# In-order attention: the two layer norms' inverse standard deviations computed on the Scalar engine as exp(-0.5 ln(var + eps)), with the waits around them

A Trainium2 kernel in raw Bass, reviewed for correctness before it was run.

## The reference

~~~python
import numpy as np
import jax
import jax.numpy as jnp
def _softmax(x, axis=-1):
    return jax.nn.softmax(x, axis=axis)
def _gelu(x):
    return jax.nn.gelu(x, approximate=True)
def _silu(x):
    return jax.nn.silu(x)
def _sigmoid(x):
    return jax.nn.sigmoid(x)
def _layernorm(x, axis=-1, eps=1e-05):
    m = jnp.mean(x, axis=axis, keepdims=True)
    v = jnp.var(x, axis=axis, keepdims=True)
    return (x - m) / jnp.sqrt(v + eps)
def _scatter_add(tgt, idx, src, axis=0):
    return tgt.at[idx].add(src)
def _segment_sum(src, seg, n):
    return jax.ops.segment_sum(src, seg, n)
kernel_name = 'mk_gnn_resnorm_d2_gnn_r8_756aa2'
def setup_inputs(seed: int=0):
    np.random.seed(seed)
    _w = jnp.asarray
    def _rec_inputs():
        import jax
        import jax.numpy as jnp
        _gk = jax.random.key(seed)
        x = -0.0001126 + 1 * jax.random.normal(jax.random.fold_in(_gk, 1), (12500, 256), jnp.float32)
        _s = jax.random.randint(jax.random.fold_in(_gk, 2), (100000,), 0, 12500, jnp.int32)
        _d = jax.random.randint(jax.random.fold_in(_gk, 3), (100000,), 0, 12500, jnp.int32)
        _loop = jnp.arange(12500, dtype=jnp.int32)
        src = jnp.concatenate([_s, _d, _loop])
        dst = jnp.concatenate([_d, _s, _loop])
        _o = jnp.argsort(dst, stable=True)
        src = src[_o]
        dst = dst[_o]
        edge_attr_4 = 0.00117183 + 1.0004 * jax.random.normal(jax.random.fold_in(_gk, 12), (212500, 4), jnp.float32)
        edge_attr_8 = -0.000615933 + 0.999959 * jax.random.normal(jax.random.fold_in(_gk, 13), (212500, 8), jnp.float32)
        node_vec1 = jax.random.uniform(jax.random.fold_in(_gk, 15), (12500, 1), jnp.float32, 0.0, 1)
        return (x, src, dst, edge_attr_4, edge_attr_8, node_vec1)
    x, src, dst, edge_attr_4, edge_attr_8, node_vec1 = _rec_inputs()
    def _L0_gnn_setup():
        import jax, jax.numpy as jnp
        import numpy as np
        import math
        N = 3750
        E = 75000
        MUL = 64
        NES = 8
        FCN = 64
        NUM_NEIGHBORS = 20.0
        SILU_NORM = 1.679
        INV_SQRT3 = 1.0 / math.sqrt(3.0)
        def _split(x):
            return (x[:, :MUL], x[:, MUL:].reshape(-1, MUL, 3))
        key = jax.random.key(seed)
        ks = jax.random.split(key, 16)
        inp = {'node_input': jax.random.normal(ks[0], (N, 4 * MUL), jnp.float32), 'node_attr': jnp.ones((N, 1), jnp.float32), 'edge_src': jax.random.randint(ks[1], (E,), 0, N), 'edge_dst': jax.random.randint(ks[2], (E,), 0, N), 'edge_attr': jax.random.normal(ks[3], (E, 4), jnp.float32), 'edge_scalars': jax.random.normal(ks[4], (E, NES), jnp.float32), 'sc_w0': jax.random.normal(ks[5], (MUL, MUL), jnp.float32), 'sc_w1': jax.random.normal(ks[6], (MUL, MUL), jnp.float32), 'lin1_w0': jax.random.normal(ks[7], (MUL, MUL), jnp.float32), 'lin1_w1': jax.random.normal(ks[8], (MUL, MUL), jnp.float32), 'fc_w1': jax.random.normal(ks[9], (NES, FCN), jnp.float32), 'fc_w2': jax.random.normal(ks[10], (FCN, 4 * MUL), jnp.float32), 'lin2_w00': jax.random.normal(ks[11], (MUL, MUL), jnp.float32), 'lin2_w01': jax.random.normal(ks[12], (MUL, MUL), jnp.float32), 'lin2_w10': jax.random.normal(ks[13], (MUL, MUL), jnp.float32), 'lin2_w11': jax.random.normal(ks[14], (MUL, MUL), jnp.float32)}
        return inp
    _L0_gnn_all = _L0_gnn_setup()
    _L0_gnn_in = {k: v for k, v in _L0_gnn_all.items() if k in ('sc_w0', 'sc_w1', 'lin1_w0', 'lin1_w1', 'fc_w1', 'fc_w2', 'lin2_w00', 'lin2_w01', 'lin2_w10', 'lin2_w11')}
    del _L0_gnn_all
    def _L1_gnn_setup():
        import jax, jax.numpy as jnp
        import numpy as np
        N_NODES = 6250
        N_EDGES = 100000
        IN_CH = 256
        HEADS = 8
        HEAD_DIM = 32
        NEG_SLOPE = 0.2
        LN_EPS = 1e-05
        SOFTMAX_EPS = 1e-16
        key = jax.random.key(seed)
        k1, k2, k3, k4 = jax.random.split(key, 4)
        x = jax.random.normal(k1, (N_NODES, IN_CH), dtype=jnp.float32)
        edge_index = jax.random.randint(k2, (2, N_EDGES), 0, N_NODES, dtype=jnp.int64)
        lin_w = jax.random.normal(k3, (IN_CH, HEADS * HEAD_DIM), dtype=jnp.float32) * (1.0 / np.sqrt(IN_CH))
        att = jax.random.normal(k4, (HEADS, 2 * HEAD_DIM), dtype=jnp.float32) * 0.1
        ln_w = jnp.ones((HEADS * HEAD_DIM,), dtype=jnp.float32)
        ln_b = jnp.zeros((HEADS * HEAD_DIM,), dtype=jnp.float32)
        return {'x': x, 'edge_index': edge_index, 'lin_w': lin_w, 'att': att, 'ln_w': ln_w, 'ln_b': ln_b}
    _L1_gnn_all = _L1_gnn_setup()
    _L1_gnn_in = {k: v for k, v in _L1_gnn_all.items() if k in ('lin_w', 'att', 'ln_w', 'ln_b')}
    del _L1_gnn_all
    return {'x': x, 'src': src, 'dst': dst, 'edge_attr_4': edge_attr_4, 'edge_attr_8': edge_attr_8, 'node_vec1': node_vec1, 'L0_gnn_sc_w0': _L0_gnn_in['sc_w0'], 'L0_gnn_sc_w1': _L0_gnn_in['sc_w1'], 'L0_gnn_lin1_w0': _L0_gnn_in['lin1_w0'], 'L0_gnn_lin1_w1': _L0_gnn_in['lin1_w1'], 'L0_gnn_fc_w1': _L0_gnn_in['fc_w1'], 'L0_gnn_fc_w2': _L0_gnn_in['fc_w2'], 'L0_gnn_lin2_w00': _L0_gnn_in['lin2_w00'], 'L0_gnn_lin2_w01': _L0_gnn_in['lin2_w01'], 'L0_gnn_lin2_w10': _L0_gnn_in['lin2_w10'], 'L0_gnn_lin2_w11': _L0_gnn_in['lin2_w11'], 'L1_gnn_lin_w': _L1_gnn_in['lin_w'], 'L1_gnn_att': _L1_gnn_in['att'], 'L1_gnn_ln_w': _L1_gnn_in['ln_w'], 'L1_gnn_ln_b': _L1_gnn_in['ln_b']}
def reference(x, src, dst, edge_attr_4, edge_attr_8, node_vec1, L0_gnn_sc_w0, L0_gnn_sc_w1, L0_gnn_lin1_w0, L0_gnn_lin1_w1, L0_gnn_fc_w1, L0_gnn_fc_w2, L0_gnn_lin2_w00, L0_gnn_lin2_w01, L0_gnn_lin2_w10, L0_gnn_lin2_w11, L1_gnn_lin_w, L1_gnn_att, L1_gnn_ln_w, L1_gnn_ln_b):
    import jax
    import jax.numpy as jnp
    def _L0_gnn_ref(node_input, node_attr, edge_src, edge_dst, edge_attr, edge_scalars, sc_w0, sc_w1, lin1_w0, lin1_w1, fc_w1, fc_w2, lin2_w00, lin2_w01, lin2_w10, lin2_w11):
        import jax, jax.numpy as jnp
        import numpy as np
        import math
        N = 3750
        E = 75000
        MUL = 64
        NES = 8
        FCN = 64
        NUM_NEIGHBORS = 20.0
        SILU_NORM = 1.679
        INV_SQRT3 = 1.0 / math.sqrt(3.0)
        def _split(x):
            return (x[:, :MUL], x[:, MUL:].reshape(-1, MUL, 3))
        n = node_input.shape[0]
        inv_mul = 1.0 / math.sqrt(MUL)
        x0, x1 = _split(node_input)
        a = node_attr
        s0 = x0 @ sc_w0 * a * inv_mul
        s1 = jnp.einsum('nuc,uv->nvc', x1, sc_w1) * a[:, :, None] * inv_mul
        y0 = x0 @ lin1_w0 * a * inv_mul
        y1 = jnp.einsum('nuc,uv->nvc', x1, lin1_w1) * a[:, :, None] * inv_mul
        h = jax.nn.silu(edge_scalars @ fc_w1 * (1.0 / math.sqrt(NES))) * SILU_NORM
        w = h @ fc_w2 * (1.0 / math.sqrt(FCN))
        w_a, w_b, w_c, w_d = (w[:, :MUL], w[:, MUL:2 * MUL], w[:, 2 * MUL:3 * MUL], w[:, 3 * MUL:])
        xg0 = y0[edge_src]
        xg1 = y1[edge_src]
        ea0 = edge_attr[:, :1]
        ea1 = edge_attr[:, 1:4]
        mid0 = w_a * xg0 * ea0
        mid1 = w_b * jnp.einsum('euc,ec->eu', xg1, ea1) * INV_SQRT3
        mid2 = (w_c * xg0)[:, :, None] * ea1[:, None, :]
        mid3 = (w_d * ea0)[:, :, None] * xg1
        mids = jnp.concatenate([mid0, mid1, mid2.reshape(-1, 3 * MUL), mid3.reshape(-1, 3 * MUL)], axis=1)
        agg = jax.ops.segment_sum(mids, edge_dst, num_segments=n)
        agg = agg * (1.0 / math.sqrt(NUM_NEIGHBORS))
        z0a = agg[:, :MUL]
        z0b = agg[:, MUL:2 * MUL]
        z1a = agg[:, 2 * MUL:5 * MUL].reshape(n, MUL, 3)
        z1b = agg[:, 5 * MUL:].reshape(n, MUL, 3)
        inv2 = 1.0 / math.sqrt(2 * MUL)
        o0 = (z0a @ lin2_w00 + z0b @ lin2_w01) * a * inv2
        o1 = (jnp.einsum('nuc,uv->nvc', z1a, lin2_w10) + jnp.einsum('nuc,uv->nvc', z1b, lin2_w11)) * a[:, :, None] * inv2
        c_s = math.sin(math.pi / 8.0)
        c_x = math.cos(math.pi / 8.0)
        out0 = c_s * s0 + c_x * o0
        out1 = c_s * s1 + c_x * o1
        return jnp.concatenate([out0, out1.reshape(n, 3 * MUL)], axis=1)
    def _L1_gnn_ref(x, edge_index, lin_w, att, ln_w, ln_b):
        import jax, jax.numpy as jnp
        import numpy as np
        N_NODES = 6250
        N_EDGES = 100000
        IN_CH = 256
        HEADS = 8
        HEAD_DIM = 32
        NEG_SLOPE = 0.2
        LN_EPS = 1e-05
        SOFTMAX_EPS = 1e-16
        N = x.shape[0]
        src, dst = (edge_index[0], edge_index[1])
        xp = (x @ lin_w).reshape(N, HEADS, HEAD_DIM)
        att_i, att_j = (att[:, :HEAD_DIM], att[:, HEAD_DIM:])
        a_i = jnp.einsum('nhc,hc->nh', xp, att_i)
        a_j = jnp.einsum('nhc,hc->nh', xp, att_j)
        alpha = a_i[dst] + a_j[src]
        alpha = jnp.where(alpha >= 0, alpha, NEG_SLOPE * alpha)
        amax = jax.ops.segment_max(alpha, dst, num_segments=N)
        amax = jnp.where(jnp.isfinite(amax), amax, 0.0)
        ex = jnp.exp(alpha - amax[dst])
        denom = jax.ops.segment_sum(ex, dst, num_segments=N)
        alpha = ex / (denom[dst] + SOFTMAX_EPS)
        msg = xp[src] * alpha[:, :, None]
        out = jax.ops.segment_sum(msg, dst, num_segments=N)
        out = out.reshape(N, HEADS * HEAD_DIM)
        mu = out.mean(axis=-1, keepdims=True)
        var = ((out - mu) ** 2).mean(axis=-1, keepdims=True)
        out = (out - mu) * jax.lax.rsqrt(var + LN_EPS) * ln_w + ln_b
        out = jax.nn.elu(out)
        return out + x
    edge_index = jnp.stack([src, dst])
    x = _layernorm(x + _L0_gnn_ref(x, node_vec1, src, dst, edge_attr_4, edge_attr_8, L0_gnn_sc_w0, L0_gnn_sc_w1, L0_gnn_lin1_w0, L0_gnn_lin1_w1, L0_gnn_fc_w1, L0_gnn_fc_w2, L0_gnn_lin2_w00, L0_gnn_lin2_w01, L0_gnn_lin2_w10, L0_gnn_lin2_w11), axis=-1)
    x = _layernorm(x + _L1_gnn_ref(x, edge_index, L1_gnn_lin_w, L1_gnn_att, L1_gnn_ln_w, L1_gnn_ln_b), axis=-1)
    return x
_drawn_inputs = setup_inputs
def setup_inputs(seed=0):
    import zlib
    import numpy as np
    out = dict(_drawn_inputs(seed))
    spreads = {'L1_gnn_ln_w': (1.0, 0.2), 'L1_gnn_ln_b': (0.0, 0.1)}
    factors = {}
    for name, (base, spread) in spreads.items():
        noise = np.random.default_rng([zlib.crc32(name.encode()), seed]).standard_normal(out[name].shape)
        drawn = base * np.exp(spread * noise) if base else spread * noise
        out[name] = jnp.asarray(drawn.astype(out[name].dtype))
    for name, factor in factors.items():
        out[name] = (out[name] * factor).astype(out[name].dtype)
    return out
~~~

## The kernel before

This version passed the check below.

Parts that the change does not touch are left out, as marked.

~~~python
import math
from contextlib import ExitStack
import concourse.bass as bass
from concourse import mybir
from concourse.alu_op_type import AluOpType as ALU
F32 = mybir.dt.float32
I32 = mybir.dt.int32
ACT = mybir.ActivationFunctionType
AX = mybir.AxisListType.X
P = 128
NODES = 12500
EDGES = 212500
FEAT = 256
MUL = 64
SCALARS = 8
HEADS = 8
HEAD_DIM = FEAT // HEADS
BATCH = 7
BATCHES = 2 * math.ceil(NODES / P / BATCH / 2)
NODE_TILES = BATCHES * BATCH
NODES_PAD = NODE_TILES * P
TILES = 14
HALF = TILES // 2
GROUP = TILES * P
GROUPS = 2 * math.ceil(EDGES / GROUP / 2)
EDGES_PAD = GROUPS * GROUP
PER_ROW = EDGES_PAD // P
WINDOW = 128
TABLE = NODES_PAD + WINDOW
ROUNDS = math.ceil(NODES_PAD / WINDOW)
ROUND_BLOCK = 14
BANKS = 4
AHEAD = 3
TURN = 4
SUB_TURN = 3
RUN = 3
SUB = RUN * P
ROWS = 32
GROUP_SUBS = 4
SUB_TILES = GROUP_SUBS * RUN
SUB_GROUPS = math.ceil(EDGES / (GROUP_SUBS * SUB))
SUBS = SUB_GROUPS * GROUP_SUBS
FULL_SUBS = math.ceil(EDGES / SUB)
TURN_SUBS = SUB_TURN * GROUP_SUBS
SUB_TURNS = math.ceil(SUB_GROUPS / SUB_TURN)
NODE_PAIR = 2 * P
NODE_PAIRS = NODES_PAD // NODE_PAIR
LOOP_PAIRS = SUB_TURNS - 2
TAIL_PAIRS = NODE_PAIRS - LOOP_PAIRS
SUM_WIDE = 10 * MUL
SUB_META = 6 * GROUP_SUBS * RUN
ATT_GROUPS = math.ceil(EDGES / GROUP)
HIDDEN_AT, COPY_AT, ADD_AT = 7, 1, 4
NEG = -1e30
SILU_NORM = 1.679
LN_EPS = 1e-5
SOFTMAX_EPS = 1e-16
NEG_SLOPE = 0.2
C_S = math.sin(math.pi / 8.0)
C_X = math.cos(math.pi / 8.0)
CONV_SCALE = C_X / math.sqrt(20.0) / math.sqrt(2 * MUL)
SELF_SCALE = C_S / math.sqrt(MUL)
# ... lines 63 to 82 left out
class Phase:
# ... lines 84 to 92 left out
    def sb(self, name, shape, dt=F32):
        return self.stack.enter_context(self.nc.sbuf_tensor(f"{self.name}_{name}", shape, dt))
    def ps(self, name, shape, dt=F32):
        return self.stack.enter_context(self.nc.psum_tensor(f"{self.name}_{name}", shape, dt))
    def sem(self, name):
        owner = self if self.kept is None else self.kept
        s = owner.stack.enter_context(self.nc.semaphore(f"{self.name}_{name}"))
# ... lines 100 to 115 left out
def project_sources(nc, io, c, y, att):
    DEEP = 4
    with Phase(nc, "lin1") as ph:
# ... lines 119 to 129 left out
        NODE_WEIGHTS = 14 + 2 * HEADS
# ... lines 131 to 141 left out
        with nc.Block(no_gpsimd_drain=True) as block:
# ... lines 143 to 169 left out
            def _(dve):
                nc.vector.memset(w[:], 0.0).then_inc(zeroed, 1)
                nc.vector.memset(c["one_row"][:], 1.0).then_inc(made, 1)
                nc.vector.memset(c["ln_eps"][:], LN_EPS).then_inc(made, 1)
                dve.wait_ge(loaded, 96)
                nc.vector.memset(c["first_dst"][:, 0:1], 0).then_inc(made, 1)
# ... lines 176 to 297 left out
            def _(act):
                act.wait_ge(factored, 1)
                for s in range(BATCHES):
                    if s >= DEEP:
                        act.wait_ge(y_out[s % DEEP], 16 * (s // DEEP))
                    for k in range(BATCH):
                        act.wait_ge(product, BATCH * s + k + 1)
                        nc.scalar.activation(yb[:, s % DEEP, k], acc[k][:, 0:FEAT], ACT.Copy,
                                             scale=c["factor8"][:, BATCH * s + k:BATCH * s + k + 1]).then_inc(scaled, 1)
                act.wait_ge(att_w_done, 1)
                nc.scalar.activation(c["w_proj"][:, :, FEAT:],
# ... lines 309 to 369 left out
def convolve_edges(nc, io, c, y, sums):
    with Phase(nc, "conv") as ph:
# ... lines 372 to 409 left out
        with Phase(nc, "conv_r") as rs:
# ... lines 411 to 418 left out
            def one_round():
                place()
                with nc.Block() as block:
# ... lines 422 to 514 left out
                    def _(act):
                        def silu(g, b, first):
# ... lines 517 to 521 left out
                            for q in range(2):
                                a = nc.scalar.activation(flat[:, q * half:(q + 1) * half], psum_h[q][:, 0:half],
                                                         ACT.Silu, scale=1.0 / math.sqrt(SCALARS))
                            a.then_inc(silu_done, 1)
                        def copy_out(g, b, first):
# ... lines 527 to 530 left out
                        def pair(i, first, last):
                            if first:
                                silu(0, 0, True)
                            for b in range(2):
                                g = 2 * i + b
                                for k in range(TILES):
# ... lines 537 to 542 left out
                                    nc.scalar.activation(mids[:, s, 0:4], raw[:, s, 0:4], ACT.Copy,
                                                         scale=ea[:, b, 4 * k:4 * k + 1]).then_inc(ad_done, 1)
                            if last:
                                copy_out(GROUPS - 1, 1, False)
# ... lines 547 to 619 left out
def convolve_in_order(nc, io, c, y, sums, x1, xpa, att, kept):
    PAIRS = SUB_TILES // 2
    HALF_PAIRS = PAIRS // 2
    DEPTH = SUB_TILES
    LEAD = 10
    with Phase(nc, "sub", kept) as ph:
# ... lines 626 to 649 left out
        stats = ph.sb("stats", [P, 2, 6])
        mean_var = ph.sb("mean_var", [P, 2, 2])
        std = ph.sb("std", [P, 2])
        rstd = ph.sb("rstd", [P, 2])
        out = ph.sb("out", [P, 2, 2, FEAT])
        out_t = ph.sb("out_t", [P, 2, 2, P])
# ... lines 656 to 679 left out
        stat_done, aggr_done = ph.sem("stat_done"), ph.sem("aggr_done")
        std_done, rstd_done, out_done = ph.sem("std_done"), ph.sem("rstd_done"), ph.sem("out_done")
        t_done, t_copied, p_done, p_copied = ph.sem("t_done"), ph.sem("t_copied"), ph.sem("p_done"), ph.sem("p_copied")
        pair_xt_dram = io["pair_x_t"].rearrange("(c f) n -> f c n", c=2)
        LAST_SUBS = FULL_SUBS - GROUP_SUBS * (SUB_GROUPS - 1)
        LAST_TILES = LAST_SUBS * RUN
# ... lines 686 to 701 left out
        with nc.Block(no_gpsimd_drain=True) as block:
# ... lines 703 to 977 left out
            def _(act):
                def silu(g, b, q, early):
# ... lines 980 to 982 left out
                    nc.scalar.activation(ht[:, b, q * HALF_PAIRS:(q + 1) * HALF_PAIRS].rearrange("f u p -> f (u p)"),
                                         psum_h[:, 0:HALF_PAIRS * P], ACT.Silu, scale=1.0 / math.sqrt(SCALARS))\
                        .then_inc(silu_done, 1)
                def copy_out(g, b, i, s):
# ... lines 987 to 993 left out
                def take_sums(n, j, bank, first):
# ... lines 995 to 997 left out
                    nc.scalar.activation(rows_t[:, j].rearrange("p q n -> p (q n)"), bank[:], ACT.Copy)\
                        .then_inc(turned_copied, 1)
                def root(n):
                    act.wait_ge(aggr_done, n + 1)
                    nc.scalar.activation(std[:], mean_var[:, :, 1], ACT.Sqrt, bias=c["ln_eps"][:]).then_inc(std_done, 1)
                def take_normed(n, bank, first):
                    act.wait_ge(t_done, n + 1)
# ... lines 1005 to 1015 left out
                def turn(i):
# ... lines 1017 to 1021 left out
                    for b in range(SUB_TURN):
# ... lines 1023 to 1044 left out
                        if b == 2 and sums_pair(i):
                            root(i - 1)
                in_subs(act, turn)
                for e in range(TAIL_PAIRS + 1):
# ... lines 1049 to 1056 left out
                    if e < TAIL_PAIRS:
                        root(tail[e][0])
                    if e + 1 < TAIL_PAIRS:
                        for j in range(2):
                            take_sums(tail[e + 1][0], j, psum_w[:, j], False)
            @block.vector
            def _(dve):
# ... lines 1064 to 1140 left out
                def moments(n):
# ... lines 1142 to 1145 left out
                    for j in range(2):
                        last = nc.vector.bn_aggr(mean_var[:, j], stats[:, j])
                    last.then_inc(aggr_done, 1)
                def normalise(n, buf, past, first):
                    dve.wait_ge(std_done, n + 1)
                    nc.vector.reciprocal(rstd[:], std[:]).then_inc(rstd_done, 1)
                    if past is not None:
                        dve.wait_ge(x1_out[buf], 16 * past)
                    if not first:
                        dve.wait_ge(t_done, n)
                    dve.wait_ge(rstd_done, n + 1)
                    for j in range(2):
                        last = nc.vector.tensor_scalar(out[:, buf, j], pre[:, j], mean_var[:, j, 0:1], rstd[:, j:j + 1],
                                                       ALU.subtract, ALU.mult)
                    last.then_inc(out_done, 1)
# ... lines 1161 to 1202 left out
def end_convolution(nc, io, c, sums, x1, xpa, att, chunks, kept=None):
    loads = 3
    OUT_AT = 5
    TURN = OUT_AT + 1
    TURNED = 4
    PAIR = 2 * BATCH
    with Phase(nc, f"mid{chunks}", kept) as ph:
# ... lines 1210 to 1224 left out
        stats = ph.sb("stats", [P, 2, BATCH, 6])
        mean_var = ph.sb("mean_var", [P, 2, BATCH, 2])
        std = ph.sb("std", [P, 2, BATCH])
        rstd = ph.sb("rstd", [P, 2, BATCH])
        out = ph.sb("out", [P, 2, BATCH, FEAT])
        out_t = ph.sb("out_t", [P, 2, 2, P])
# ... lines 1231 to 1243 left out
        stat_done, aggr_done = ph.sem("stat_done"), ph.sem("aggr_done")
        std_done, rstd_done, out_done = ph.sem("std_done"), ph.sem("rstd_done"), ph.sem("out_done")
        t_done, t_copied, p_done, p_copied = ph.sem("t_done"), ph.sem("t_copied"), ph.sem("p_done"), ph.sem("p_copied")
        att_done = ph.sem("att_done")
# ... lines 1248 to 1301 left out
        with nc.Block(no_gpsimd_drain=chunks == 5) as block:
# ... lines 1303 to 1397 left out
            def _(act):
                def pair(i, first, last):
                    def step(t, n, exists):
# ... lines 1401 to 1405 left out
                        if exists(4):
                            b, j = place_of(n - 4)
                            act.wait_ge(aggr_done, t - 3)
                            nc.scalar.activation(std[:, b, j:j + 1], mean_var[:, b, j, 1:2], ACT.Sqrt,
                                                 bias=c["ln_eps"][:]).then_inc(std_done, 1)
                        if exists(TURN):
                            r = (n - TURN) % 2
# ... lines 1413 to 1429 left out
            def _(dve):
                def fold(b, j, i, n, free):
                    if j == 0:
                        dve.wait_ge(x_in[b], 16 * loads * (i + 1))
                    if free:
                        dve.wait_ge(s_turned, PAIR * i + BATCH * b + j - 1)
                    f = fold_rows[:, n % 2]
# ... lines 1437 to 1439 left out
                def pair(i, first, last):
                    if chunks == 5 and first:
                        fold(0, 0, 0, 0, False)
                    def step(t, n, exists):
# ... lines 1444 to 1461 left out
                        if exists(3):
                            b, j = place_of(n - 3)
                            wait_alone(dve, stat_done, t - 2)
                            nc.vector.bn_aggr(mean_var[:, b, j], stats[:, b, j]).then_inc(aggr_done, 1)
                        if exists(OUT_AT):
                            b, j = place_of(n - OUT_AT)
                            dve.wait_ge(std_done, t - OUT_AT + 1)
                            nc.vector.reciprocal(rstd[:, b, j:j + 1], std[:, b, j:j + 1]).then_inc(rstd_done, 1)
                            dve.wait_ge(rstd_done, t - OUT_AT + 1)
                            if exists(OUT_AT + PAIR):
                                if j == 0:
                                    dve.wait_ge(stored[b], 16 * (i + (n - OUT_AT) // PAIR))
                                dve.wait_ge(t_done, t - OUT_AT - PAIR + 1)
                            nc.vector.tensor_scalar(out[:, b, j], pre[:, b, j], mean_var[:, b, j, 0:1],
                                                    rstd[:, b, j:j + 1], ALU.subtract, ALU.mult).then_inc(out_done, 1)
                    steps(i, first, last, step)
                in_pairs(dve, BATCHES, pair, 2)
# ... lines 1479 to 1616 left out
def attend_edges(nc, io, c, xpa, att, scores, sums):
    with Phase(nc, "att") as ph:
# ... lines 1619 to 1640 left out
        def one_round():
            place()
            with nc.Block() as block:
# ... lines 1644 to 1724 left out
                def _(act):
# ... lines 1726 to 1733 left out
                    def exponent(g, b, i, first):
# ... lines 1735 to 1737 left out
                        if not first:
                            act.wait_ge(agg_done, TILES * (g - 1))
                        nc.scalar.activation(xg[:, b, :, FEAT:], below[:], ACT.Exp).then_inc(prob_done, 1)
                    def copy_out(g, b, first):
                        act.wait_ge(agg_done, TILES * (g + 1))
# ... lines 1743 to 1809 left out
def attend_in_order(nc, io, c, xpa, att, x1, out_dram, kept):
    LINE = TILES + 2
    WIDE = FEAT + HEADS
    QUARTS = math.ceil(TILES / 4)
    PARTS = ((0, 4), (4, 8), (8, 11), (11, 14))
    with Phase(nc, "ord", kept) as ph:
# ... lines 1816 to 1835 left out
        best = ph.sb("best", [P, HEADS, LINE])
        chain_f = ph.sb("chain_f", [HEADS, 2, P + 1])
        chain_b = ph.sb("chain_b", [HEADS, P + 1])
        broken_t = ph.sb("broken_t", [HEADS, 2, P])
        raw = ph.sb("raw", [P, TILES, 2, HEADS])
        leaky = ph.sb("leaky", [P, TILES, 2, HEADS])
        zeros = ph.sb("zeros", [P, WIDE])
        below = ph.sb("below", [P, TILES, HEADS])
        tops = ph.sb("tops", [P, TURN, 2, HEADS])
        drop = ph.sb("drop", [1, HEADS])
        shrink = ph.sb("shrink", [1, HEADS])
        carry = ph.sb("carry", [1, WIDE])
        ln_row = ph.sb("ln_row", [1, 2 * FEAT])
        ln_w = ph.sb("ln_w", [P, FEAT])
        ln_b = ph.sb("ln_b", [P, FEAT])
        below_one = ph.sb("below_one", [P, 1])
        x_rows = ph.sb("x_rows", [P, 2, FEAT])
        inv = ph.sb("inv", [P, 2, HEADS])
        stats = ph.sb("stats", [P, 2, 6])
        mean_var = ph.sb("mean_var", [P, 2, 2])
        std = ph.sb("std", [P, 2])
        rstd = ph.sb("rstd", [P, 2])
        pre = ph.sb("pre", [P, 2, FEAT])
        bias = ph.sb("bias", [P, 1])
        low = ph.sb("low", [P, FEAT])
        power = ph.sb("power", [P, FEAT])
        res = ph.sb("res", [P, 2, FEAT])
        psum_s = ph.ps("s", [WINDOW, 4, P])
        psum_i = ph.ps("i", [P, 512])
        psum_m = ph.ps("m", [P, 4, P])
        psum_hand = ph.ps("hand_row", [1, 512])
        psum_prob = ph.ps("prob", [P, 512])
        psum_own = ph.ps("dve", [P, 512])
        psum_a = [ph.ps(f"a{b}", [P, 512]) for b in range(2)]
        meta_in = [ph.sem(f"meta_in{b}") for b in range(TURN)]
        rows_in = [ph.sem(f"rows_in{b}") for b in range(TURN)]
        zeroed, cleared = ph.sem("zeroed"), ph.sem("cleared")
        numbered, stepped, set_up = ph.sem("numbered"), ph.sem("stepped"), ph.sem("set_up")
        rel_done, sel_done, turned = ph.sem("rel_done"), ph.sem("sel_done"), ph.sem("turned")
        turned_copied, ai_done = ph.sem("turned_copied"), ph.sem("ai_done")
        changes, broke, prepared = ph.sem("changes"), ph.sem("broke"), ph.sem("prepared")
        own_done, ends_done, ends_turned = ph.sem("own_done"), ph.sem("ends_done"), ph.sem("ends_turned")
        started, chained, carries = ph.sem("started"), ph.sem("chained"), ph.sem("carries")
        best_done, ahead_done, own_carried = ph.sem("best_done"), ph.sem("ahead_done"), ph.sem("own_carried")
        raw_done, leaky_done, below_done, prob_done = (ph.sem(n) for n in ("raw", "leaky", "below", "prob_done"))
        handed, drop_part, drop_done = (ph.sem(n) for n in ("handed", "drop_part", "drop_done"))
        shrunk, carry_done = ph.sem("shrunk"), ph.sem("carry_done")
        msg_done, agg_done, summed = ph.sem("msg_done"), ph.sem("agg_done"), ph.sem("summed")
        copied, stored = ph.sem("agg_copied"), ph.sem("stored")
        ln_in, ln_spread, ln_made = ph.sem("ln_in"), ph.sem("ln_spread"), ph.sem("ln_made")
        x_in = [ph.sem(f"x_in{n}") for n in range(2)]
        inv_part, inv_done, divided = ph.sem("inv_part"), ph.sem("inv_done"), ph.sem("divided")
        stat_done, var_done = ph.sem("stat_done"), ph.sem("var_done")
        std_done, rstd_done = ph.sem("std_done"), ph.sem("rstd_done")
        centred, normed, low_done, power_done = (ph.sem(n) for n in ("centred", "normed", "low_done", "power_done"))
        elu_done, pre_done, bias_done, res_done = (ph.sem(n) for n in ("elu_done", "pre_done", "bias_done", "res_done"))
        line = "p h k -> p (h k)"
        spread_carries = psum_m[:].rearrange("p q f -> p (q f)")
        ramp = psum_own[:, 0:WINDOW]
        marks = psum_own[:, WINDOW:WINDOW + 2 * HEADS * LINE].rearrange("p (d h k) -> p d h k", d=2, h=HEADS)
        mine = psum_i[:, 0:TILES * HEADS].rearrange("p (k h) -> p k h", k=TILES)
        prob = psum_prob[:, 0:TILES * HEADS].rearrange("p (k h) -> p k h", k=TILES)
        def has(i, b, d):
            return type(i) is not int or 0 <= TURN * i + b + d < ATT_GROUPS
        with nc.Block(no_gpsimd_drain=True) as block:
            @block.sync
            def _(sp):
                def start_of(g):
                    return sp.value_load(c["start_i"][0:1, bass.ds(g, 1)], min_val=0, max_val=NODES_PAD)
                def load(g, b, first):
                    if not first:
                        wait_alone(sp, below_done, g - TURN + 1)
                    sp.dma_start(meta[:, b], io["att_meta"][bass.ds(g, 1)].rearrange("o p k -> (o p) k"))\
                        .then_inc(meta_in[b], 16)
# ... lines 1910 to 2063 left out
            def _(act):
                def take_own(g, b, i, first):
                    act.wait_ge(rows_in[b], 16 * TILES * (i + 1))
                    if not first:
                        act.wait_ge(best_done, g)
                    nc.scalar.activation(own[:, :, 1:TILES + 1], xg[:, b, :, FEAT:].rearrange("p k h -> p h k"),
                                         ACT.Copy).then_inc(own_done, 1)
                def turn_out(g, q, first):
                    act.wait_ge(turned, QUARTS * g + q + 1)
                    if q == 0 and not first:
                        act.wait_ge(ai_done, g)
                    size = min(4, TILES - 4 * q)
                    nc.scalar.activation(sel_t[:, 4 * q:4 * q + size], psum_s[:, 0:size], ACT.Copy)\
                        .then_inc(turned_copied, 1)
                def exponent(g, b, first):
                    act.wait_ge(below_done, g + 1)
                    if not first:
                        act.wait_ge(msg_done, TILES * g)
                    nc.scalar.activation(xg[:, b, :, FEAT:], below[:], ACT.Exp)
                    nc.scalar.activation(prob, below[:], ACT.Exp).then_inc(prob_done, 1)
                def copy_out(g, b):
                    act.wait_ge(summed, g + 1)
                    nc.scalar.activation(agg_s[:, b % 2], psum_a[b % 2][:, 0:WIDE], ACT.Copy).then_inc(copied, 1)
                def root(ready):
                    act.wait_ge(var_done, ready)
                    nc.scalar.activation(std[:], mean_var[:, :, 1], ACT.Sqrt, bias=c["ln_eps"][:]).then_inc(std_done, 1)
                def powers(g, b):
                    act.wait_ge(normed, g + 1)
                    nc.scalar.activation(low[:], psum_a[b % 2][:, 0:FEAT], ACT.Relu, scale=-1.0, bias=below_one[:])\
                        .then_inc(low_done, 1)
                    act.wait_ge(low_done, g + 1)
                    nc.scalar.activation(power[:], low[:], ACT.Exp, scale=-1.0).then_inc(power_done, 1)
                def results(g, b, free):
                    act.wait_ge(bias_done, g + 2)
                    if not free:
                        act.wait_ge(stored, 16 * (g - 1))
                    nc.scalar.activation(res[:, b % 2], pre[:, b % 2], ACT.Identity, scale=rstd[:, 1:2],
                                         bias=bias[:]).then_inc(res_done, 1)
                def turn(i):
                    if type(i) is int and i == 0:
                        act.wait_ge(set_up, 2)
                        take_own(0, 0, 0, True)
                        for q in range(QUARTS):
                            turn_out(0, q, True)
                        exponent(0, 0, True)
                    for b in range(TURN):
                        g = TURN * i + b
                        if not has(i, b, 0):
                            break
                        more = has(i, b, 1)
                        after, after_i = (b + 1) % TURN, i + (b + 1) // TURN
                        if has(i, b, -1):
                            copy_out(g - 1, (b - 1) % TURN)
                        if more:
                            take_own(g + 1, after, after_i, False)
                            for q in range(QUARTS):
                                turn_out(g + 1, q, False)
                        if has(i, b, -1):
                            act.wait_ge(drop_done, g)
                            nc.scalar.activation(shrink[:], drop[:], ACT.Exp).then_inc(shrunk, 1)
                            root(2 * g - 1)
                            powers(g - 1, (b - 1) % TURN)
                            if has(i, b, -2):
                                results(g - 2, (b - 2) % TURN, not has(i, b, -4))
                        if more:
                            exponent(g + 1, after, False)
                    if type(i) is int and i > 0:
                        g, b = ATT_GROUPS - 1, (ATT_GROUPS - 1) % TURN
                        copy_out(g, b)
                        root(2 * g + 1)
                        results(g - 1, (b - 1) % TURN, False)
                        powers(g, b)
                        root(2 * g + 2)
                        results(g, b, False)
                in_turns(act, ATT_GROUPS, TURN, turn)
            @block.vector
            def _(dve):
                nc.vector.memset(psum_own[:], NEG).then_inc(set_up, 1)
                nc.vector.memset(own[:], NEG).then_inc(set_up, 1)
                nc.vector.memset(hand[:], 0.0).then_inc(set_up, 1)
                nc.vector.memset(chain_b[:], NEG).then_inc(set_up, 1)
                nc.vector.memset(chain_f[:], NEG).then_inc(set_up, 1)
                nc.vector.tensor_copy(first_row[:], c["ident"][0:1, :]).then_inc(set_up, 1)
                nc.vector.memset(below_one[:], -1.0).then_inc(set_up, 1)
                nc.vector.memset(mean_var[:], 1.0).then_inc(set_up, 1)
                nc.vector.memset(zeros[:], 0.0).then_inc(zeroed, 1)
                dve.wait_ge(set_up, 8)
                nc.vector.tensor_copy(ramp, c["ramp"][:]).then_inc(set_up, 1)
                nc.vector.tensor_tensor(step_f[:, 1:], c["start_b"][:, 1:], c["start_b"][:, 0:GROUPS - 1],
                                        ALU.subtract).then_inc(stepped, 1)
                dve.wait_ge(stepped, 1)
                dve.wait_ge(numbered, 1)
                nc.vector.tensor_scalar(hand[:, 1:], step_f[:, 1:], row_no[:], None, ALU.is_equal)\
# ... lines 2157 to 2248 left out
                    nc.vector.tensor_scalar(inv[:, 0], psum_a[b % 2][:, FEAT:WIDE], SOFTMAX_EPS, None, ALU.add)\
                        .then_inc(inv_part, 1)
                def invert(g):
                    dve.wait_ge(inv_part, g + 1)
                    nc.vector.reciprocal(inv[:, 1], inv[:, 0]).then_inc(inv_done, 1)
                def divide(g, b):
                    dve.wait_ge(inv_done, g + 1)
                    x = rows_of(b).rearrange("p (h d) -> p h d", h=HEADS)
                    nc.vector.tensor_tensor(x, x, inv[:, 1].unsqueeze(2).to_broadcast([P, HEADS, HEAD_DIM]),
                                            ALU.mult).then_inc(divided, 1)
                def spreads(g, b, n):
                    if n == 0:
                        dve.wait_ge(divided, g + 1)
                        nc.vector.bn_stats(stats[:, 0], rows_of(b)).then_inc(stat_done, 1)
                    else:
                        dve.wait_ge(pre_done, g + 1)
                        nc.vector.bn_stats(stats[:, 1], pre[:, b % 2]).then_inc(stat_done, 1)
                def moments(g, n):
                    wait_alone(dve, stat_done, 2 * g + n + 1)
                    nc.vector.bn_aggr(mean_var[:, n], stats[:, n]).then_inc(var_done, 1)
                def invert_roots(g):
                    dve.wait_ge(std_done, g + 1)
                    nc.vector.reciprocal(rstd[:], std[:]).then_inc(rstd_done, 1)
                def centre(g, b):
                    nc.vector.scalar_tensor_tensor(out=rows_of(b), in0=rows_of(b), scalar=mean_var[:, 0, 0:1],
                                                   in1=ln_w[:], op0=ALU.subtract, op1=ALU.mult).then_inc(centred, 1)
                def shift_mean(g):
                    dve.wait_ge(rstd_done, g + 1)
                    nc.vector.scalar_tensor_tensor(out=bias[:], in0=mean_var[:, 1, 0:1], scalar=-1.0,
                                                   in1=rstd[:, 1:2], op0=ALU.mult, op1=ALU.mult)\
                        .then_inc(bias_done, 1)
                def norm(g, b):
                    dve.wait_ge(centred, g + 1)
                    nc.vector.scalar_tensor_tensor(out=rows_of(b), in0=rows_of(b), scalar=rstd[:, 0:1], in1=ln_b[:],
                                                   op0=ALU.mult, op1=ALU.add).then_inc(normed, 1)
                def elu(g, b):
                    dve.wait_ge(power_done, g + 1)
                    nc.vector.scalar_tensor_tensor(out=rows_of(b), in0=rows_of(b), scalar=-1.0, in1=power[:],
                                                   op0=ALU.max, op1=ALU.add).then_inc(elu_done, 1)
                def add_x(g, b, times):
                    dve.wait_ge(elu_done, g + 1)
                    dve.wait_ge(x_in[b % 2], times)
                    nc.vector.scalar_tensor_tensor(out=pre[:, b % 2], in0=x_rows[:, b % 2], scalar=2.0, in1=rows_of(b),
                                                   op0=ALU.mult, op1=ALU.add).then_inc(pre_done, 1)
                def fall(g, b):
# ... lines 2294 to 2314 left out
                def turn(i):
# ... lines 2316 to 2324 left out
                    for b in range(TURN):
# ... lines 2326 to 2335 left out
                            denominators(g - 1, before)
                        if more:
                            find_ends(g + 1)
                        if past:
                            invert(g - 1)
                            divide(g - 1, before)
                        weigh(g, b, 1)
                        if past:
                            spreads(g - 1, before, 0)
                        if more:
                            chain(g + 1, after, False)
                        if past:
                            fall(g, b)
                            moments(g - 1, 0)
                        weigh(g, b, 2)
                        if past:
                            scale_carry(g)
                        if more:
                            maxima(g + 1)
                        if past:
                            invert_roots(g - 1)
                            centre(g - 1, before)
                            shift_mean(g - 1)
                            norm(g - 1, before)
                        weigh(g, b, 3)
                        if has(i, b, 2):
                            select(g + 2, (b + 2) % TURN, i + (b + 2) // TURN, not has(i, b, 2 - TURN))
                        if more:
                            logits(g + 1, after, False)
                        if past:
                            elu(g - 1, before)
                            add_x(g - 1, before, 16 * (2 * i + (b + 1) // 2))
                            spreads(g - 1, before, 1)
                            moments(g - 1, 1)
                    if type(i) is int and i > 0:
                        g, b = ATT_GROUPS - 1, (ATT_GROUPS - 1) % TURN
                        denominators(g, b)
                        invert(g)
                        divide(g, b)
                        spreads(g, b, 0)
                        moments(g, 0)
                        invert_roots(g)
                        centre(g, b)
                        shift_mean(g)
                        norm(g, b)
                        elu(g, b)
                        add_x(g, b, 16 * (g // 2 + 1))
                        spreads(g, b, 1)
                        moments(g, 1)
                        invert_roots(g + 1)
                        shift_mean(g + 1)
                in_turns(dve, ATT_GROUPS, TURN, turn)
def end_attention(nc, io, c, heads, x1, out_dram):
    with Phase(nc, "end") as ph:
        ln_row = ph.sb("ln_row", [1, 2 * FEAT])
        ones = ph.sb("ones", [1, P])
        ln_wb = ph.sb("ln_wb", [P, 2, FEAT])
        shape = [P, 2, BATCH, FEAT]
        rows = ph.sb("rows", [P, 2, BATCH, FEAT + HEADS])
        xn = ph.sb("xn", shape)
        inv = ph.sb("inv", [P, 2, BATCH, HEADS])
        o = ph.sb("o", [P, BATCH, FEAT])
        u = ph.sb("u", shape)
        low = ph.sb("low", shape)
        pre = ph.sb("pre", [P, BATCH, FEAT])
        res = ph.sb("res", shape)
        stats = ph.sb("stats", [P, 2, BATCH, 6])
        mean_var = ph.sb("mean_var", [P, 2, BATCH, 2])
        std = ph.sb("std", [P, 2, BATCH])
        rstd = ph.sb("rstd", [P, 2, BATCH])
        bias = ph.sb("bias", [P, 2, BATCH])
        psum_ln = ph.ps("ln", [P, 512])
        ln_in, one_set, ln_spread, ln_made = ph.sem("ln_in"), ph.sem("one_set"), ph.sem("ln_spread"), ph.sem("ln_made")
# ... lines 2409 to 2411 left out
        sum_done, inv_done, o_done = ph.sem("sum_done"), ph.sem("inv_done"), ph.sem("o_done")
        stat_done, var_done, std_done = ph.sem("stat_done"), ph.sem("var_done"), ph.sem("std_done")
        rstd_done, bias_done, normed = ph.sem("rstd_done"), ph.sem("bias_done"), ph.sem("normed")
        weighed, u_done, low_done, exp_done = (ph.sem(n) for n in ("weighed", "u_done", "low_done", "exp_done"))
        elu_done, pre_done, out_done = ph.sem("elu_done"), ph.sem("pre_done"), ph.sem("out_done")
        flat = "p j f -> p (j f)"
        with nc.Block() as block:
# ... lines 2419 to 2456 left out
            def _(act):
                def root(s, b, n):
                    act.wait_ge(var_done, BATCH * (2 * s + n + 1) if n == 0 else BATCH * (2 * s + 2))
                    nc.scalar.activation(std[:, n], mean_var[:, n, :, 1], ACT.Sqrt, bias=c["ln_eps"][:])\
                        .then_inc(std_done, 1)
                def norm(to, of, n, sem):
                    for j in range(BATCH):
                        nc.scalar.activation(to[:, j], of[:, j], ACT.Identity, scale=rstd[:, n, j:j + 1],
                                             bias=bias[:, n, j:j + 1]).then_inc(sem, 1)
                def pair(i, first, last):
                    for b in range(2):
                        s = 2 * i + b
                        root(s, b, 0)
                        act.wait_ge(bias_done, 2 * s + 1)
                        norm(u[:, b], o, 0, normed)
                        act.wait_ge(low_done, s + 1)
                        nc.scalar.activation(low[:, b], low[:, b], ACT.Exp).then_inc(exp_done, 1)
                        root(s, b, 1)
                        act.wait_ge(bias_done, 2 * s + 2)
                        if not first:
                            act.wait_ge(stored[b], 16 * i)
                        for j in range(BATCH):
                            a = nc.scalar.activation(res[:, b, j], pre[:, j], ACT.Identity,
                                                     scale=rstd[:, 1, j:j + 1], bias=bias[:, 1, j:j + 1])
                        a.then_inc(out_done, 1)
                in_pairs(act, BATCHES, pair)
            @block.vector
            def _(dve):
# ... lines 2485 to 2488 left out
                def norms(x, n, count):
# ... lines 2490 to 2492 left out
                    for j in range(BATCH):
                        nc.vector.bn_aggr(mean_var[:, n, j], stats[:, n, j]).then_inc(var_done, 1)
                    dve.wait_ge(std_done, count)
                    nc.vector.reciprocal(rstd[:, n], std[:, n]).then_inc(rstd_done, 1)
                    dve.wait_ge(rstd_done, count)
                    nc.vector.scalar_tensor_tensor(out=bias[:, n], in0=mean_var[:, n, :, 0], scalar=-1.0,
                                                   in1=rstd[:, n], op0=ALU.mult, op1=ALU.mult).then_inc(bias_done, 1)
                def pair(i, first, last):
                    for b in range(2):
# ... lines 2502 to 2505 left out
                        dve.wait_ge(sum_done, s + 1)
                        nc.vector.reciprocal(inv[:, 1], inv[:, 0]).then_inc(inv_done, 1)
                        dve.wait_ge(inv_done, s + 1)
                        for j in range(BATCH):
# ... lines 2510 to 2515 left out
                        norms(o, 0, 2 * s + 1)
                        dve.wait_ge(normed, BATCH * (s + 1))
                        wide = [P, BATCH, FEAT]
                        nc.vector.tensor_tensor(u[:, b], u[:, b], ln_wb[:, 0:1].to_broadcast(wide),
# ... lines 2520 to 2539 left out
def gnn(nc, io, out):
    def scratch(name, shape):
        return nc.dram_tensor(name, shape, F32, kind="Internal").ap()
# ... lines 2543 to 2550 left out
    with ExitStack() as ctx:
        def keep(name, shape, dt=F32):
            return ctx.enter_context(nc.sbuf_tensor(name, shape, dt))
        c = {
            "ident": keep("ident", [P, P]), "ramp": keep("ramp", [P, WINDOW]), "one_row": keep("one_row", [1, P]),
            "ln_eps": keep("ln_eps_col", [P, 1]),
            "factor": keep("factor", [P, NODE_TILES]), "pair_factor": keep("pair_factor", [P, NODE_TILES]), "factor8": keep("factor8", [P, NODE_TILES]),
            "first_dst": keep("first_dst", [1, GROUPS], I32), "last_dst": keep("last_dst", [1, GROUPS], I32),
# ... lines 2559 to 2643 left out
def kernel(**inputs):
# ... lines 2645 to 2648 left out
    io = {name[3:-5]: nc.dram_tensor(name, v.shape, mybir.dt.from_np(v.dtype), kind="ExternalInput").ap()
          for name, v in arrays.items()}
    out = nc.dram_tensor("out_0_dram", (TABLE, FEAT), F32, kind="ExternalOutput").ap()
# ... lines 2652 to 2655 left out
~~~

## The change

The in-order attention phase needs 1/sqrt(var + eps) for two layer norms per group. It took a Sqrt on the Scalar engine and a reciprocal on the Vector engine, so the Scalar engine alternated between Sqrt and Exp in every group. The new version computes Ln and then Exp with scale -0.5, both on the Scalar engine, which lets one table set holding ln and exp serve the loop. It also takes one small instruction off the Vector engine's path, and lets `centre` start before the roots are ready.

~~~diff
--- before.py
+++ after.py
@@ -1852,9 +1852,9 @@
         x_rows = ph.sb("x_rows", [P, 2, FEAT])
         inv = ph.sb("inv", [P, 2, HEADS])
         stats = ph.sb("stats", [P, 2, 6])
         mean_var = ph.sb("mean_var", [P, 2, 2])
-        std = ph.sb("std", [P, 2])
+        log_var = ph.sb("log_var", [P, 2])
         rstd = ph.sb("rstd", [P, 2])
         pre = ph.sb("pre", [P, 2, FEAT])
         bias = ph.sb("bias", [P, 1])
         low = ph.sb("low", [P, FEAT])
@@ -1885,9 +1885,9 @@
         ln_in, ln_spread, ln_made = ph.sem("ln_in"), ph.sem("ln_spread"), ph.sem("ln_made")
         x_in = [ph.sem(f"x_in{n}") for n in range(2)]
         inv_part, inv_done, divided = ph.sem("inv_part"), ph.sem("inv_done"), ph.sem("divided")
         stat_done, var_done = ph.sem("stat_done"), ph.sem("var_done")
-        std_done, rstd_done = ph.sem("std_done"), ph.sem("rstd_done")
+        log_done, rstd_done = ph.sem("log_done"), ph.sem("rstd_done")
         centred, normed, low_done, power_done = (ph.sem(n) for n in ("centred", "normed", "low_done", "power_done"))
         elu_done, pre_done, bias_done, res_done = (ph.sem(n) for n in ("elu_done", "pre_done", "bias_done", "res_done"))
         line = "p h k -> p (h k)"
         spread_carries = psum_m[:].rearrange("p q f -> p (q f)")
@@ -2083,11 +2083,17 @@
                     nc.scalar.activation(prob, below[:], ACT.Exp).then_inc(prob_done, 1)
                 def copy_out(g, b):
                     act.wait_ge(summed, g + 1)
                     nc.scalar.activation(agg_s[:, b % 2], psum_a[b % 2][:, 0:WIDE], ACT.Copy).then_inc(copied, 1)
-                def root(ready):
+                def inverse_roots(g, ready, free):
                     act.wait_ge(var_done, ready)
-                    nc.scalar.activation(std[:], mean_var[:, :, 1], ACT.Sqrt, bias=c["ln_eps"][:]).then_inc(std_done, 1)
+                    nc.scalar.activation(log_var[:], mean_var[:, :, 1], ACT.Ln, bias=c["ln_eps"][:])\
+                        .then_inc(log_done, 1)
+                    if not free:
+                        act.wait_ge(bias_done, g)
+                        act.wait_ge(normed, g)
+                    act.wait_ge(log_done, g + 1)
+                    nc.scalar.activation(rstd[:], log_var[:], ACT.Exp, scale=-0.5).then_inc(rstd_done, 1)
                 def powers(g, b):
                     act.wait_ge(normed, g + 1)
                     nc.scalar.activation(low[:], psum_a[b % 2][:, 0:FEAT], ACT.Relu, scale=-1.0, bias=below_one[:])\
                         .then_inc(low_done, 1)
@@ -2120,21 +2126,21 @@
                                 turn_out(g + 1, q, False)
                         if has(i, b, -1):
                             act.wait_ge(drop_done, g)
                             nc.scalar.activation(shrink[:], drop[:], ACT.Exp).then_inc(shrunk, 1)
-                            root(2 * g - 1)
+                            inverse_roots(g - 1, 2 * g - 1, not has(i, b, -2))
                             powers(g - 1, (b - 1) % TURN)
                             if has(i, b, -2):
                                 results(g - 2, (b - 2) % TURN, not has(i, b, -4))
                         if more:
                             exponent(g + 1, after, False)
                     if type(i) is int and i > 0:
                         g, b = ATT_GROUPS - 1, (ATT_GROUPS - 1) % TURN
                         copy_out(g, b)
-                        root(2 * g + 1)
+                        inverse_roots(g, 2 * g + 1, False)
                         results(g - 1, (b - 1) % TURN, False)
                         powers(g, b)
-                        root(2 * g + 2)
+                        inverse_roots(g + 1, 2 * g + 2, False)
                         results(g, b, False)
                 in_turns(act, ATT_GROUPS, TURN, turn)
             @block.vector
             def _(dve):
@@ -2265,12 +2271,10 @@
                         nc.vector.bn_stats(stats[:, 1], pre[:, b % 2]).then_inc(stat_done, 1)
                 def moments(g, n):
                     wait_alone(dve, stat_done, 2 * g + n + 1)
                     nc.vector.bn_aggr(mean_var[:, n], stats[:, n]).then_inc(var_done, 1)
-                def invert_roots(g):
-                    dve.wait_ge(std_done, g + 1)
-                    nc.vector.reciprocal(rstd[:], std[:]).then_inc(rstd_done, 1)
                 def centre(g, b):
+                    dve.wait_ge(var_done, 2 * g + 1)
                     nc.vector.scalar_tensor_tensor(out=rows_of(b), in0=rows_of(b), scalar=mean_var[:, 0, 0:1],
                                                    in1=ln_w[:], op0=ALU.subtract, op1=ALU.mult).then_inc(centred, 1)
                 def shift_mean(g):
                     dve.wait_ge(rstd_done, g + 1)
@@ -2352,9 +2356,8 @@
                             scale_carry(g)
                         if more:
                             maxima(g + 1)
                         if past:
-                            invert_roots(g - 1)
                             centre(g - 1, before)
                             shift_mean(g - 1)
                             norm(g - 1, before)
                         weigh(g, b, 3)
@@ -2373,17 +2376,15 @@
                         invert(g)
                         divide(g, b)
                         spreads(g, b, 0)
                         moments(g, 0)
-                        invert_roots(g)
                         centre(g, b)
                         shift_mean(g)
                         norm(g, b)
                         elu(g, b)
                         add_x(g, b, 16 * (g // 2 + 1))
                         spreads(g, b, 1)
                         moments(g, 1)
-                        invert_roots(g + 1)
                         shift_mean(g + 1)
                 in_turns(dve, ATT_GROUPS, TURN, turn)
 def end_attention(nc, io, c, heads, x1, out_dram):
     with Phase(nc, "end") as ph:
~~~

## The check

The check is the build for the chip, then a run in the instruction-level simulator with its race detector on. The run must end, and the outputs must be finite and agree with the reference within bounds. The ways it can end:

A. it passes
B. a data race: two accesses to the same memory (SBUF, PSUM or DRAM) that nothing orders, a PSUM bank conflict among them
C. a semaphore race: a wait that different increments can meet, or an increment or clear that is not ordered with a wait and can change what the wait sees
D. deadlock or hang: instructions wait on each other for ever, whether the build finds the cycle, the simulator stops, or the run times out
E. NaN or inf turns up in an output or on the way
F. wrong values: finite, but they differ from the reference by more than the check allows
G. a read of memory that was never written or still holds another tile's data, or an access out of bounds
H. the build refuses the kernel: no space, an operand or instruction that the hardware rules do not allow, or a check of the builder such as low-precision accumulation
I. the chip stops the program with an error

## The review, before the run

Write g for the group whose first norm is in hand. `inverse_roots(g, 2 * g + 1, …)` gives column 0 of `rstd` for g and column 1 for g-1.

**`rstd`, the riskiest buffer.** Its writer moved from Vector to Scalar. Its readers are `shift_mean` and `norm` on Vector and `results` on Scalar.
- Overwrite: Exp(g) must follow `shift_mean(g-1)` and `norm(g-1)`. These are increment number g of `bias_done` and `normed`, and the code waits for exactly g on both.
- The earlier `results(g-2)` read is ahead of Ln(g) in Scalar program order, and Exp(g) waits for Ln(g) through `log_done`. The old reciprocal relied on the same order through `std_done`.
- Read: `shift_mean(g)` waits `rstd_done` at g+1. `norm(g)` and `results(g-1)` follow it, the latter through `bias_done` at g+1.

**`log_var`.** Ln to Exp is a same-engine read after write, which needs a semaphore (the Trainium skill, "VectorE: DVE Perf Modes", measured the stale read for a ScalarE accumulator output too). `act.wait_ge(log_done, g + 1)` provides it. Ln(g) overwrites only after `var_done` 2g+1. That increment is behind `shift_mean(g-1)`, which waited for Exp(g-1).

**`mean_var`.** Ln reads both variances. `moments(g, 1)` overwrites column 1 after `shift_mean(g)` has waited for `rstd_done`, hence after Ln(g). `moments(g+1, 0)` is later still. The set-up memset to 1.0 covers column 1 for group 0.

**`centre`, the place that deserves the least trust.** It lost the `std_done` wait that ordered it behind `bn_aggr`. The new `dve.wait_ge(var_done, 2 * g + 1)` restores this: `moments(g, 0)` is increment 2g+1.
- `centre` now runs before Scalar's root, so PSUM needs a look. It writes the group's `psum_a` bank.
- Scalar touches that bank in `copy_out` and in `powers`. `divide` already rewrote those rows earlier in the same trip, so the order against `copy_out` never came from `std_done`. `powers` waits `normed`, which is behind `centre`.
- Ln and Exp touch SBUF only.

**`bias`.** `shift_mean(g)` overwrites what `results(g-2)` read. It waits for Exp(g), which is after `results(g-2)` on Scalar.

**Counts.**
- First call: trip 1 passes index 0, `ready` 1 and `free` true, because `has(0, 1, -2)` is false. Trip 2 passes index 1, `ready` 3, and waits `bias_done` and `normed` at 1.
- `ATT_GROUPS` is ceil(212500/1792) = 119. The trips call indices 0 to 117, and the tail calls 118 (`ready` 237) and 119 (`ready` 238).
- That makes 120 increments each of `log_done` and `rstd_done`. The last waits are `log_done` 120 on Scalar, `rstd_done` 120 in `shift_mean(119)` and `bias_done` 120 in `results(118)`. The last `normed` wait in `inverse_roots` is 119, met by `norm(118)`.

**Semaphore races.** Exp(g) raises `rstd_done` past g only after `shift_mean(g-1)`, the waiter for g. `bias_done` and `normed` reach g+1 only after `rstd_done` g+1, which is behind Scalar's waits for g. `var_done` stops at 2g+1 until Exp(g). No increment overtakes a wait.

**Deadlock.** Vector formerly blocked on Scalar's root at this point of the trip and now blocks one step later. Scalar's new waits on `bias_done` and `normed` name work that precedes `moments(g, 0)`, already awaited, and the one on `log_done` names its own Ln just ahead. No cycle appears.

**Numerics and build.** Variance is non-negative and eps is 1e-5, so Ln's argument is positive. A zero row gives exp(5.76), about 316, the same as before. The Trainium skill, "ScalarE: Activation LUTs", lists Ln and a set with both exp and ln, and puts exp error in the hundreds of ULP at worst, about 2e-5 relative. Shapes match: `[P, 2]` in and out. Every visible use of `std`, `std_done`, `root` and `invert_roots` in this phase is gone, and the semaphore count is unchanged.

Chances: A 0.90, B 0.03, C 0.02, D 0.01, E 0.01, F 0.01, G 0.005, H 0.01, I 0.005.

Forecast: A.

## The result

The version passed the check.

## An earlier try

An earlier version of this change failed with a data race:

~~~text
RaceCondition: Single-core race (core 0)
READ(ord_mean_var) without proper synchronization with prior op WRITE(ord_mean_var) which is DVE instruction #10349, but this READ is only synchronized with DVE instructions through #10348.
Prior Instruction I-10191 : DVE BNStatsAggregate out=[dt.float32@ord_mean_var_set:[[4, 128], [1, 2]]] in=[dt.float32@ord_stats_set:[[12, 128], [1, 6]]]  update:S[ord_var_done]++1
Current Instruction I-10196 : DVE TensorScalarPtr out=[dt.float32@ord_a1_set:[[512, 128], [1, 256]]] in=[dt.float32@ord_a1_set:[[512, 128], [1, 256]], dt.float32@ord_mean_var_set:[[4, 128], [1, 1]], dt.float32@ord_ln_w_set:[[256, 128], [1, 256]]] op0=AluOpType.subtract reverse0=False op1=AluOpType.mult reverse1=False apply_transpose=False is_tensor_scalar_addr=False is_scalar_tensor_tensor=True is_tensor_tensor_scan=False negate_second_output=False  update:S[ord_centred]++1
~~~

From that version to this one:

~~~diff
--- before.py
+++ after.py
@@ -2267,18 +2267,19 @@
                         dve.wait_ge(divided, g + 1)
                         nc.vector.bn_stats(stats[:, 0], rows_of(b)).then_inc(stat_done, 1)
                     else:
                         dve.wait_ge(pre_done, g + 1)
                         nc.vector.bn_stats(stats[:, 1], pre[:, b % 2]).then_inc(stat_done, 1)
                 def moments(g, n):
                     wait_alone(dve, stat_done, 2 * g + n + 1)
                     nc.vector.bn_aggr(mean_var[:, n], stats[:, n]).then_inc(var_done, 1)
                 def centre(g, b):
+                    dve.wait_ge(var_done, 2 * g + 1)
                     nc.vector.scalar_tensor_tensor(out=rows_of(b), in0=rows_of(b), scalar=mean_var[:, 0, 0:1],
                                                    in1=ln_w[:], op0=ALU.subtract, op1=ALU.mult).then_inc(centred, 1)
                 def shift_mean(g):
                     dve.wait_ge(rstd_done, g + 1)
                     nc.vector.scalar_tensor_tensor(out=bias[:], in0=mean_var[:, 1, 0:1], scalar=-1.0,
                                                    in1=rstd[:, 1:2], op0=ALU.mult, op1=ALU.mult)\
                         .then_inc(bias_done, 1)
                 def norm(g, b):
                     dve.wait_ge(centred, g + 1)
~~~

## Why

The earlier try decides the main point. It differs from this version by one line, `dve.wait_ge(var_done, 2 * g + 1)` at the head of `centre`, and it stopped with a data race on `ord_mean_var`. With the line, the run passed.

**`centre` after `moments(g, 0)`.** `nc.vector.bn_aggr(mean_var[:, n], stats[:, n]).then_inc(var_done, 1)` writes the mean that `centre` takes as `scalar=mean_var[:, 0, 0:1]`. Both run on Vector, and program order alone does not satisfy the race detector: the read was "only synchronized with DVE instructions through #10348", one short of the aggregate.

Before the change the order came by a detour. The aggregate raised `var_done`, Scalar's `root` waited for it and raised `std_done`, and `invert_roots`, called just ahead of `centre`, waited with `dve.wait_ge(std_done, g + 1)`. Deleting `invert_roots` because its reciprocal was no longer needed also deleted the only wait that covered `centre` in the last groups, where no `maxima` runs between the aggregate and `centre`. `shift_mean` still waits `rstd_done`, but it is called after `centre`.

The number in the new wait matters. Each group raises `var_done` twice, so `moments(g, 0)` is increment 2g+1. A wait for `2 * g` would be met by `moments(g - 1, 1)` and leave the same read open (not run).

**`rstd` after its change of writer.** Vector reads it in `shift_mean` behind `dve.wait_ge(rstd_done, g + 1)`, and `norm` follows. `results` on Scalar is behind `act.wait_ge(bias_done, g + 2)`, and `shift_mean` raises that only after the Exp.

Against overwriting, `inverse_roots` waits `bias_done` and `normed` at g. Much of that is also given elsewhere: `powers(g - 1)` has already waited `normed` at g on Scalar, and from index 2 on `results(g - 2)` has waited `bias_done` at g. The run does not show whether either new wait is necessary.

**`log_var` between Ln and Exp.** `act.wait_ge(log_done, g + 1)` orders the two Scalar instructions. The calls carry indices 0 to 119 (`ATT_GROUPS` is 119), one increment each, so g+1 is the increment of the same call. Without the line this would be a read after write on one engine of the kind the earlier try was stopped for (not run).

**`mean_var` against Ln.** Ln reads both columns. `moments(g, 1)` rewrites column 1 only after `shift_mean(g)` has waited for the Exp that follows that Ln. For group 0, column 1 holds 1.0 from `nc.vector.memset(mean_var[:], 1.0)`.

**Values.** exp(-0.5 ln(v + eps)) equals 1/sqrt(v + eps), and `bias=c["ln_eps"][:]` keeps Ln's argument positive. The outputs agreed with the reference within bounds.

**Not settled.** The pass says nothing of speed, nor whether the build really used one table set for the loop.

## On a chip

The Trainium skill, "ScalarE: Activation LUTs", says Ln and Exp are table approximations on the chip; it lists a 400 ULP budget for exp and none for ln, so the error of `rstd` on hardware is open. The same page names a set holding both functions, but nothing shown tells whether the loop's table loads fell or the kernel became faster.

## The review in hindsight

The forecast was right, and the step that decided it is borne out by the earlier try: "It lost the `std_done` wait that ordered it behind `bn_aggr`. The new `dve.wait_ge(var_done, 2 * g + 1)` restores this". The review named `centre` as the place of least trust, and that is the one line whose absence failed. It also checked the count, 2g+1 for `moments(g, 0)`, against two increments per group.

The treatment of `rstd` was sound. It could have added that Scalar's own `powers` and `results` already wait for the same `normed` and `bias_done` values in nearly every trip, which closes the overwrite twice over.

## What to carry to other kernels

When an instruction is deleted, list every later access its wait was covering, including those that do not touch the deleted instruction's own operands. A wait on another engine's semaphore may be the only thing ordering two instructions of the same engine. Where the second reads what the first wrote and no other wait covers the pair, it needs another wait or an explicit drain once the detour is gone, here a wait on a semaphore the producer already raised; check that no earlier increment can meet its count.
